# A change to a kernel

A Trainium2 kernel in raw Bass. Each change is traced through the code before it is run; then its result is given, and at the end why.

## The inputs

The reference program's inputs, by name, type and shape:

~~~text
L0_attn_x: float32 [16, 256, 128]
L0_attn_w_qkv: float32 [128, 384]
L0_attn_w_out: float32 [128, 128]
L0_attn_b_out: float32 [128]
L0_attn_proj: float32 [16, 8, 32]
L0_ffn_router_w: float32 [8, 128]
L0_ffn_router_b: float32 [8]
L0_ffn_temperature: float32 [1]
L0_ffn_wg: float32 [8, 128, 256]
L0_ffn_wp: float32 [8, 128, 256]
L0_ffn_wo: float32 [8, 256, 128]
~~~

## The kernel

This version passes the check below. Parts that the changes do not touch are left out, as marked.

~~~python
from contextlib import ExitStack
import concourse.bass as bass
from concourse import mybir
F32 = mybir.dt.float32
F32R = mybir.dt.float32r
I32 = mybir.dt.int32
ALU = mybir.AluOpType
ACT = mybir.ActivationFunctionType
AX_X = mybir.AxisListType.X
P = 128
LN_EPS = 1e-5
DEN_EPS = 1e-6
GATE_EPS = 1e-8
SINKHORN_ITERS = 3
SQRT_TABLE = "sqrt_and_others"
EXP_LN_TABLE = "natural_log_exp_and_others"
def build_program(nc, x, wqT, wkT, wv, w_out, b_out, proj, router_wT, router_b, temperature, w_expert, out):
    D = wv.shape[0]
    NT = x.shape[1] // D
    NB = NT // 2
    HEADS, F = 16, proj.shape[1]
    HD = D // HEADS
    E = router_wT.shape[1]
    FF = w_expert.shape[2] // 3
# ... lines 25 to 29 left out
    AUG = VC + HC
    TOPK = 2
    ST = 256
    SLOT_TILES = (NT * P * TOPK - E) // ST + E
# ... lines 34 to 47 stand in the diff
        def sem(name):
            return ctx.enter_context(nc.semaphore(name))
        ident = sb("ident", [P, P])
        ones = sb("ones", [P, P])
        earlier = sb("earlier", [P, P])
        head_of_row = sb("head_of_row", [P, HEADS])
        chunk_mask = sb("chunk_mask", [P, AUG])
        rank_of_expert = sb("rank_of_expert", [P, E])
# ... lines 56 to 64 stand in the diff
        proj_sb = sb("proj_sb", [P, F])
        proj_diag = sb("proj_diag", [P, HEADS, F])
        w_feat = sb("w_feat", [P, 2, FEAT])
# ... lines 68 to 73 left out
        moments = sb("moments", [P, NT, 2])
        std = sb("std", [P, NT])
        rstd = sb("rstd", [P, NT])
        shift = sb("shift", [P, NT])
# ... lines 78 to 88 left out
        W = NT * E
# ... lines 90 to 94 left out
        gate_exp, gates, rest = (sb(n, [P, W]) for n in ("gate_exp", "gates", "rest"))
        gate_sum, gate_inv, best_rank = (sb(n, [P, NT]) for n in ("gate_sum", "gate_inv", "best_rank"))
        top = [sb(f"top{k}", [P, NT]) for k in range(TOPK)]
# ... lines 98 to 104 stand in the diff
        tiles_f, tiles_end, first_slot = (sb(n, [P, E]) for n in ("tiles_f", "tiles_end", "first_slot"))
        slot_f = [sb(f"slot_f{k}", [P, NT]) for k in range(TOPK)]
        slot_i = [sb(f"slot_i{k}", [P, NT], I32) for k in range(TOPK)]
        past = sb("past", [P, SLOT_TILES, E])
# ... lines 109 to 123 stand in the diff
        x_landed = [sem(f"x_landed{g}") for g in range(NG)]
        feature_weights_landed, weights_landed, zeros_landed = (
            sem(n) for n in ("feature_weights_landed", "weights_landed", "zeros_landed"))
        zeros_set, consts_set, ident_set, chunk_mask_set = (
            sem(n) for n in ("zeros_set", "consts_set", "ident_set", "chunk_mask_set"))
        stats_done, moments_done, std_done, rstd_done, shift_done = (
            sem(n) for n in ("stats_done", "moments_done", "std_done", "rstd_done", "shift_done"))
        xn_by_dve, xn_by_act = sem("xn_by_dve"), sem("xn_by_act")
        xnT_ready, xnT_copied, scores_ready, base_added = (
            sem(n) for n in ("xnT_ready", "xnT_copied", "scores_ready", "base_added"))
        diag_ready, w_feat_ready, w_feat_copied = sem("diag_ready"), sem("w_feat_ready"), sem("w_feat_copied")
        xT_staged = [sem(f"xT_staged{i}") for i in range(2)]
        z_ready, z_negmax, z_shifted, feat_ready = (
            sem(n) for n in ("z_ready", "z_negmax", "z_shifted", "feat_ready"))
        v_ready, v_copied, kv_ready, kv_masked = (sem(n) for n in ("v_ready", "v_copied", "kv_ready", "kv_masked"))
        qT_ready, qT_copied, nd_ready, den_step, att_ready = (
            sem(n) for n in ("qT_ready", "qT_copied", "nd_ready", "den_step", "att_ready"))
        attT_ready, attT_copied, proj_ready, acc_added = (
            sem(n) for n in ("attT_ready", "attT_copied", "proj_ready", "acc_added"))
        route_step = sem("route_step")
        row_shifted, row_exped, row_summed, row_lned, row_normed = (
            sem(n) for n in ("row_shifted", "row_exped", "row_summed", "row_lned", "row_normed"))
        cols_in, col_maxed, col_summed, col_lned, col_normed, rows_in = (
            sem(n) for n in ("cols_in", "col_maxed", "col_summed", "col_lned", "col_normed", "rows_in"))
        gates_exped, mask_ready, counts_ready, slots_ready, experts_ready = (
# ... lines 149 to 162 stand in the diff
            return (j % 2) * NB + j // 2
        def by_tile(t):
            return t[:, :].rearrange("p (i e) -> p i e", e=E)
# ... lines 166 to 171 left out
        def late(v, n):
            return not isinstance(v, int) or v >= n
        def attend_early(engine, step):
            step(-1, -1, 1, back=False, tail=False, route=True)
            step(0, 0, 0, tail=False, route=True)
            for b in range(1, LOOP_FROM):
                step(b, b // 2, b % 2)
            with engine.Fori(LOOP_FROM // 2, EARLY // 2) as i:
                step(2 * i, i, 0)
                step(2 * i + 1, i, 1)
        def attend_late(step):
            for b in range(EARLY, NB + 1):
# ... lines 184 to 191 stand in the diff
            for k in range(LOOP):
                step(k // LOOP, k % LOOP)
            last = (SLOT_TILES - LOOP + 1) // LOOP
            with engine.Fori(1, last) as q:
                for r in range(LOOP):
                    step(q, r)
            for k in range(LOOP * last, SLOT_TILES):
                step(k // LOOP, k % LOOP)
        block = ctx.enter_context(nc.Block())
        @block.sync
        def _(sp):
            for g in range(NG):
                cols = slice(g * GROUP * D, (g + 1) * GROUP * D)
                sp.dma_start(acc[:, g * GROUP:(g + 1) * GROUP, :].rearrange("p j d -> p (j d)"),
                             x[:, cols]).then_inc(x_landed[g], 16)
            for dst, src in ((wv_sb[:, :], wv), (w_out_sb[:, :], w_out), (b_out_sb[:, :], b_out.broadcast_to([P, D])),
# ... lines 208 to 218 stand in the diff
                sp.wait_ge(v_ready, f - 1)
                cols = bass.ds(f * (2 * P), 2 * P)
                sp.dma_start(xT_stage[par][:, :], xnT[:, cols]).then_inc(xT_staged[par], 16)
            sp.wait_ge(xnT_copied, NG)
            with sp.Fori(LOOP_FROM // 2, EARLY // 2) as i:
# ... lines 224 to 237 stand in the diff
                if late(k, LOOP):
# ... lines 239 to 255 stand in the diff
            for i in range(2):
                sp.wait_ge(scattered[i], 16 * NT * TOPK // 2)
# ... lines 258 to 273 stand in the diff
            pool.memset(head_of_row[:, :], 1.0).then_inc(zeros_set, 1)
            pool.memset(earlier[:, :], 1.0).then_inc(zeros_set, 1)
# ... lines 276 to 289 stand in the diff
            pool.iota(rank_of_expert[:, :], pattern=[[-1, E]], base=E, channel_multiplier=0,
                      allow_small_or_imprecise_dtypes=True).then_inc(consts_set, 1)
            pool.iota(tile_number[:, :, :], pattern=[[1, SLOT_TILES], [0, E]], base=0, channel_multiplier=0,
                      allow_small_or_imprecise_dtypes=True).then_inc(consts_set, 1)
            pool.wait_ge(weights_landed, 16 * N_WEIGHTS)
            for g in range(NG):
# ... lines 296 to 335 stand in the diff
            def feature_weights():
                pe.wait_ge(diag_ready, 1)
                diag = proj_diag[:, :, :].rearrange("p h f -> p (h f)")
                pe.matmul(bank[2][:, :], wkT_sb[:, :], diag, start=True, stop=True).then_inc(w_feat_ready, 1)
                pe.matmul(bank[3][:, :], wqT_sb[:, :], diag, start=True, stop=True).then_inc(w_feat_ready, 1)
            def keep_warm(n, free_bank):
                for _ in range(n):
                    pe.matmul(bank[free_bank][:, 0:P], ones[:, :], ones[:, :], start=True, stop=True)
            def transposes(g):
                if g >= 2:
                    pe.wait_ge(xnT_copied, g - 1)
# ... lines 347 to 353 stand in the diff
                for t in range(GROUP):
                    j = g * GROUP + t
                    i = routing_tile(j)
                    mm = pe.matmul(bank[ROUTE_BANK][:, i * E:(i + 1) * E], xnT[:, j * P:(j + 1) * P],
                                   router_sb[:, :], start=True, stop=True)
                mm.then_inc(scores_ready, 1)
            pe.wait_ge(consts_set, CONSTS)
# ... lines 361 to 374 left out
            def z(n, f, f_half, par):
                if n == 0 and not isinstance(f, int):
                    pe.wait_ge(xT_staged[par], 16 * (f_half + par - LOOP_FROM // 2))
                if late(f, 1):
                    pe.wait_ge(z_shifted, 4 * f + n - 3)
                pe.matmul(bank[Z_BANK + n][:, :], xT(f, par, n % 2), w_feat[:, n // 2, :],
                          start=True, stop=True).then_inc(z_ready, 1)
            def v(f, par):
                if late(f, 1):
                    pe.wait_ge(v_copied, f)
                for h in range(2):
                    mm = pe.matmul(bank[V_BANK][:, h * P:(h + 1) * P], xT(f, par, h),
                                   wv_sb[:, :], start=True, stop=True)
                mm.then_inc(v_ready, 1)
            def kv(b, par):
# ... lines 390 to 393 left out
                if isinstance(b, int) and b == EARLY:
                    pe.wait_ge(y_copied, SLOT_TILES)
                for c in range(CH):
                    for h in range(2):
                        mm = pe.matmul(bank[KV_BANK][:, c * AUG:(c + 1) * AUG], feat[par][h][:, c * P:(c + 1) * P],
                                       v_aug[par][:, h, c, :], start=(h == 0), stop=(h == 1))
                mm.then_inc(kv_ready, 1)
            def qT(h, b, par, route):
# ... lines 402 to 404 left out
                elif h == 1:
                    pe.wait_ge(slots_ready, TOPK)
                    pe.wait_ge(qT_copied, 2 * b)
                elif late(b, 2):
                    pe.wait_ge(acc_added, b - 1)
                for c in range(CH):
                    mm = pe.transpose(bank[qT_bank(h, route)][:, c * P:(c + 1) * P],
                                      feat[par][2 + h][:, c * P:(c + 1) * P], ident[:, :])
                mm.then_inc(qT_ready, 1)
            def numden(b, par):
                pe.wait_ge(qT_copied, 2 * b + 2)
                pe.wait_ge(kv_masked, b + 1)
                for h in range(2):
                    for c in range(CH):
                        at = ND + (h * CH + c) * AUG
                        mm = pe.matmul(bank[KV_BANK][:, at:at + AUG], qT_sb[h][:, c * P:(c + 1) * P],
                                       kv_sb[par][:, c, :], start=True, stop=True)
                mm.then_inc(nd_ready, 1)
            def attention_T(b):
                pe.wait_ge(att_ready, b + 1)
                for h in range(2):
                    mm = pe.transpose(bank[V_BANK][:, (2 + h) * P:(3 + h) * P], att[:, h * P:(h + 1) * P],
                                      ident[:, :])
                mm.then_inc(attT_ready, 1)
            def project(b, last, route):
# ... lines 430 to 432 left out
                for h in range(2):
                    mm = pe.matmul(bank[QT_BANK][:, h * P:(h + 1) * P], attT[:, h * P:(h + 1) * P],
                                   w_out_sb[:, :], start=True, stop=True)
                mm.then_inc(proj_ready, 1)
            def route_link(n):
# ... lines 438 to 446 left out
                elif part == 2:
                    pe.wait_ge(row_normed, n // 5 + 1)
                    for h in range(2):
                        mm = pe.transpose(bank[ROUTE_BANK][:, h * P:(h + 1) * P], row_log[:, h * P:(h + 1) * P],
                                          ident[:, :])
                    mm.then_inc(cols_in, 1)
                elif part == 4:
                    pe.wait_ge(col_normed, n // 5 + 1)
                    for h in range(2):
                        mm = pe.transpose(bank[ROUTE_BANK][:, W + h * P:W + (h + 1) * P],
                                          col_log[:, h * P:(h + 1) * P], ident[:, :])
                    mm.then_inc(rows_in, 1)
            def step(b, b_half, par, front=True, back=True, tail=True, route=False):
                f, f_half, f_par = b + 1, b_half + par, 1 - par
                link = LINKS * f if route else None
                if front:
                    z(0, f, f_half, f_par)
                elif back:
                    keep_warm(6, ROUTE_BANK)
                if route:
                    route_link(link - 1)
                if front:
                    z(1, f, f_half, f_par)
                if route:
                    for n in range(3):
                        route_link(link + n)
                    z(2, f, f_half, f_par)
                    route_link(link + 3)
                    route_link(link + 4)
                    z(3, f, f_half, f_par)
                    route_link(link + 5)
                    route_link(link + 6)
                if front:
                    v(f, f_par)
                if back:
                    kv(b, par)
                if tail:
                    attention_T(b - 1)
                if not front and back:
                    keep_warm(3, ROUTE_BANK)
                if back:
                    qT(0, b, par, route)
                if front and not route:
                    z(2, f, f_half, f_par)
                if back:
                    qT(1, b, par, route)
                if route and back:
                    route_link(link + LINKS)
                if front and not route:
                    z(3, f, f_half, f_par)
                if tail:
                    project(b - 1, last=not back, route=route)
                if not front and back:
                    keep_warm(3, Z_BANK)
                if back:
                    numden(b, par)
            pe.wait_ge(xnT_copied, NG)
# ... lines 504 to 514 stand in the diff
                pe.wait_ge(xT_low_ready, k + 1)
                pe.wait_ge(w_low_ready, k + 1)
                if late(k, 2):
                    pe.wait_ge(hidden_ready, k - 1)
                for half in range(2):
                    for c in range(FC):
                        cols = slice(half * FF + c * P, half * FF + (c + 1) * P)
# ... lines 522 to 524 left out
                        mm = pe.matmul(to, w_low[par][:, cols], xT_high[par][:, :], start=False, stop=True)
                    mm.then_inc(up_ready, 1)
            def down(k, q, r):
                pe.wait_ge(hidden_ready, k + 1)
                if late(k, 2):
                    pe.wait_ge(y_copied, k - 1)
                for t in range(2):
                    for c in range(FC):
                        at = 2 * FF + c * D
                        mm = pe.matmul(bank[6 + r % 2][:, t * D:(t + 1) * D], hidden[r % 2][:, c, t * P:(t + 1) * P],
                                       w_tile[r][:, at:at + D], start=(c == 0), stop=(c == FC - 1))
                mm.then_inc(y_ready, 1)
# ... lines 537 to 542 left out
            pe.wait_ge(v_copied, EARLY + 1)
            pe.wait_ge(z_shifted, 4 * (EARLY + 1))
            pe.wait_ge(acc_added, EARLY - 1)
            pe.wait_ge(att_ready, EARLY)
# ... lines 547 to 552 left out
        def _(act):
# ... lines 554 to 557 left out
            act.wait_ge(consts_set, CONSTS)
            def root(g):
                act.wait_ge(moments_done, g + 1)
                tiles = slice(g * GROUP, (g + 1) * GROUP)
                act.activation(std[:, tiles], moments[:, tiles, 1], ACT.Sqrt, bias=eps_tile[:, :])\
                    .then_inc(std_done, 1)
# ... lines 564 to 570 stand in the diff
                act.wait_ge(xnT_ready, g + 1)
                act.copy(xnT[:, g * GROUP * P:(g + 1) * GROUP * P], bank[g % 2][:, :]).then_inc(xnT_copied, 1)
            for g in range(NG + 2):
                if g < NG:
                    root(g)
                if 1 <= g <= NG:
# ... lines 577 to 584 left out
            def features(n, f, par):
                act.wait_ge(z_shifted, 4 * f + n + 1)
# ... lines 587 to 608 left out
            def route_link(n):
                it, part = n // 5, n % 5
                if n == 5 * SINKHORN_ITERS:
                    act.wait_ge(rows_in, SINKHORN_ITERS)
# ... lines 613 to 626 left out
            def step(b, b_half, par, front=True, back=True, tail=True, route=False):
                f, f_par = b + 1, 1 - par
                link = LINKS * f if route else None
                def links(*slots):
                    for n in slots:
                        if route:
                            route_link(link + n)
                links(0)
                if front:
                    features(0, f, f_par)
                links(1, 2)
                if front:
                    features(1, f, f_par)
                links(3, 4)
                if route:
                    features(2, f, f_par)
                    links(5, 6, 7)
                if back:
                    copy_qT(0, b, route)
                if tail:
                    copy_attT(b - 1)
                if route:
                    copy_v(f, f_par)
                if back:
                    copy_qT(1, b, route)
                if front and not route:
                    copy_v(f, f_par)
                    features(2, f, f_par)
                if front:
                    features(3, f, f_par)
            attend_early(act, step)
            def rows_high(k, q, r):
                act.wait_ge(xT_ready, k + 1)
                if late(k, 2):
                    act.wait_ge(up_ready, 2 * k - 2)
                act.copy(xT_high[r % 2][:, :], bank[r % 2][:, 0:ST]).then_inc(xT_high_ready, 1)
            def weights_high(k, q, r):
                act.wait_ge(w_landed[r], 16 * (q + 1))
                act.copy(w_high[r % 2][:, :], w_tile[r][:, 0:2 * FF]).then_inc(w_high_ready, 1)
            def relu(k, q, r):
                act.wait_ge(up_ready, 2 * k + 1)
# ... lines 668 to 684 left out
        def _(dve):
            dve.memset(chunk_mask[:, :], 0.0).then_inc(chunk_mask_set, 1)
            dve.wait_ge(chunk_mask_set, 1)
            for m in range(HC):
                rows = slice(F * m, F * (m + 1))
                dve.memset(chunk_mask[rows, HD * m:HD * (m + 1)], 1.0).then_inc(chunk_mask_set, 1)
                dve.memset(chunk_mask[rows, VC + m:VC + m + 1], 1.0).then_inc(chunk_mask_set, 1)
            def statistics(g):
                dve.wait_ge(x_landed[g], 16)
                for t in range(GROUP):
                    ins = dve.bn_stats(stats[:, g * GROUP + t, :], acc[:, g * GROUP + t, :])
                ins.then_inc(stats_done, 1)
                dve.wait_ge(stats_done, g + 1)
                for t in range(GROUP):
                    ins = dve.bn_aggr(moments[:, g * GROUP + t, :], stats[:, g * GROUP + t, :])
                ins.then_inc(moments_done, 1)
            def normalise(g):
                tiles = slice(g * GROUP, (g + 1) * GROUP)
                dve.wait_ge(std_done, g + 1)
                dve.reciprocal(rstd[:, tiles], std[:, tiles]).then_inc(rstd_done, 1)
                dve.wait_ge(rstd_done, g + 1)
                dve.scalar_tensor_tensor(shift[:, tiles], moments[:, tiles, 0], -1.0, rstd[:, tiles],
# ... lines 707 to 713 stand in the diff
                if g < NG:
                    statistics(g)
                if g >= 1:
# ... lines 717 to 727 left out
            def z_shift(n, f):
# ... lines 729 to 731 left out
                dve.tensor_tensor(z_sb[n][:, :].rearrange("p (h f) -> p h f", f=F), args(n), wide(neg_max[n], F),
                                  ALU.add).then_inc(z_shifted, 1)
            def mask_kv(b, par):
# ... lines 735 to 737 left out
                dve.tensor_tensor(kv_sb[par][:, :, :], bank[KV_BANK][:, 0:CH * AUG].rearrange("p (c a) -> p c a", c=CH),
                                  over_tiles(chunk_mask, CH), ALU.mult).then_inc(kv_masked, 1)
            nd = bank[KV_BANK][:, ND:ND + 2 * CH * AUG].rearrange("p (c a) -> p c a", a=AUG)
            def denominators(b):
                dve.wait_ge(nd_ready, b + 1)
                dve.tensor_scalar(den[:, :, :], nd[:, :, VC:AUG], DEN_EPS, None, ALU.add).then_inc(den_step, 1)
            def invert(b):
                dve.wait_ge(den_step, 2 * b + 1)
                dve.reciprocal(inv_den[:, :, :], den[:, :, :]).then_inc(den_step, 1)
            def divide(b):
# ... lines 748 to 750 left out
                dve.tensor_tensor(att[:, :].rearrange("p (c m d) -> p c m d", c=2 * CH, m=HC),
                                  nd[:, :, 0:VC].rearrange("p c (m d) -> p c m d", m=HC),
                                  inv_den[:, :, :].unsqueeze(3).broadcast_to([P, 2 * CH, HC, HD]), ALU.mult)\
                    .then_inc(att_ready, 1)
            def add_projection(b):
                dve.wait_ge(proj_ready, b + 1)
                if not late(b, 1):
                    dve.wait_ge(base_added, 2 * NG)
# ... lines 759 to 774 stand in the diff
                ins.then_inc(route_step, 1)
                dve.wait_ge(route_step, own[0])
            def choose(k, values):
                settle(dve.tensor_reduce(top[k][:, :], by_tile(values), AX_X, ALU.max))
                settle(dve.tensor_tensor(by_tile(is_best), by_tile(values), wide(top[k], E), ALU.is_equal))
# ... lines 780 to 782 left out
            def route_link(n):
                it, part = n // 5, n % 5
                if n < 5 * SINKHORN_ITERS:
                    if part == 0:
                        if it == 0:
                            dve.wait_ge(scores_ready, NG)
# ... lines 789 to 800 left out
                    elif part == 1:
                        dve.wait_ge(row_exped, it + 1)
                        dve.tensor_reduce(row_sum[:, :], by_tile(row_exp), AX_X, ALU.add).then_inc(row_summed, 1)
# ... lines 804 to 811 left out
                    elif part == 4:
                        dve.wait_ge(col_lned, it + 1)
                        dve.tensor_scalar(col_log[:, :], bank[ROUTE_BANK][:, 0:W], col_negmax[:, :], col_ln[:, :],
                                          ALU.add, ALU.subtract).then_inc(col_normed, 1)
                elif n == 5 * SINKHORN_ITERS:
# ... lines 817 to 819 left out
                    settle(dve.reciprocal(gate_inv[:, :], gate_sum[:, :]))
                    settle(dve.tensor_tensor(by_tile(gates), by_tile(gate_exp), wide(gate_inv, E), ALU.mult))
                    choose(0, gates)
                elif n == 5 * SINKHORN_ITERS + 1:
                    settle(dve.scalar_tensor_tensor(rest[:, :], chosen[0][:, :], -4.0, gates[:, :], ALU.mult, ALU.add))
# ... lines 825 to 837 stand in the diff
                                       bank[ROUTE_BANK][:, W:2 * W].rearrange("p (i e) -> p i e", e=E)))
                settle(dve.tensor_tensor_scan(prefix[:, :, :].rearrange("p e i -> p (e i)"),
                                              scan_keep[:, :, :].rearrange("p e i -> p (e i)"),
                                              totals[:, :, :].rearrange("p e i -> p (e i)"), 0.0, ALU.mult, ALU.add))
                settle(dve.tensor_scalar(padded_i[:, :], prefix[:, :, NT - 1], float(ST - 1), None, ALU.add))
# ... lines 843 to 850 left out
                settle(dve.tensor_tensor(by_tile(position), bank[ROUTE_BANK][:, 0:W].rearrange("p (i e) -> p i e", e=E),
                                         start[:, :, :].rearrange("p e i -> p i e"), ALU.add))
                for k in range(TOPK):
                    settle(dve.tensor_tensor(picked[k][:, :], chosen[k][:, :], position[:, :], ALU.mult))
                    settle(dve.tensor_reduce(slot_f[k][:, :], by_tile(picked[k]), AX_X, ALU.add))
                    dve.tensor_copy(slot_i[k][:, :], slot_f[k][:, :]).then_inc(slots_ready, 1)
# ... lines 857 to 863 stand in the diff
                if divides:
                    denominators(b - 1)
                    invert(b - 1)
                    divide(b - 1)
                if front:
# ... lines 869 to 879 left out
                if front:
                    z_shift(1, f)
                if route:
# ... lines 883 to 894 stand in the diff
                    z_shift(2, f)
                if route:
                    route_link(link + 5)
                if front:
# ... lines 899 to 903 left out
                if back and route:
                    mask_kv(b, par)
# ... lines 906 to 913 stand in the diff
            dve.wait_ge(chunk_mask_set, 1 + 2 * HC)
            dve.wait_ge(consts_set, CONSTS)
            dve.wait_ge(weights_landed, 16 * N_WEIGHTS)
            settle(dve.tensor_scalar(temp_lim[:, :], temp_sb[:, :], 0.1, None, ALU.max))
            settle(dve.reciprocal(inv_temp[:, :], temp_lim[:, :]))
# ... lines 919 to 922 left out
            def rows_low(k, q, r):
                dve.wait_ge(xT_high_ready, k + 1)
                dve.tensor_tensor(xT_low[r % 2][:, :], bank[r % 2][:, 0:ST], xT_high[r % 2][:, :].bitcast(F32),
                                  ALU.subtract).then_inc(xT_low_ready, 1)
            def multiply(k, q, r):
                dve.wait_ge(relu_done, k + 1)
                dve.wait_ge(up_ready, 2 * k + 2)
                if late(k, 2):
                    dve.wait_ge(y_ready, k - 1)
                dve.tensor_tensor(hidden[r % 2][:, :, :].rearrange("p c s -> p (c s)"), bank[4 + r % 2][:, :],
# ... lines 933 to 959 stand in the diff
    import concourse.bacc as bacc
    from concourse.bass_utils import run_bass_kernel_spmd
    x = np.asarray(L0_attn_x)
    B, T, D = x.shape
    NT = B * T // P
    w_qkv = np.asarray(L0_attn_w_qkv)
    wg, wp, wo = (np.asarray(a) for a in (L0_ffn_wg, L0_ffn_wp, L0_ffn_wo))
    E, _, FF = wg.shape
# ... lines 968 to 989 left out
~~~

## The check

Each version is built for the chip and then run in the instruction-level simulator with its race detector on. The run must end, and the outputs must be finite and agree with the reference within bounds. A version can fail by a data race, a semaphore race, a deadlock, NaN or inf, wrong values, a read of memory that it has not written, or a refusal by the build. The simulator fills memory that was never written with NaN and refuses most reads of bytes that still belong to an earlier tile. The race detector takes semaphore waits and drains, with what follows from them, as order. Queue order serves between TensorE's matmuls and transposes, except in the row-tile case below; on another engine it does not order a compute instruction's write after an earlier compute instruction's read, whatever the distance. It also counts as data races, when nothing orders them, two engines on one PSUM bank and 32-partition quadrant, reads included; two matmuls from different row tiles of one tiling mode into one bank and quadrant; and two Pool instructions in which different Q7 cores both read or both write the same 16 partitions, the cores being counted from each operand's start partition. A wait on an engine's compute instruction covers its earlier compute instructions. Most reads of SBUF or PSUM bytes last written under another tensor's name are refused, padding included.

## Change 1, to the kernel above

~~~diff
--- before.py
+++ after.py
@@ -34,14 +34,18 @@
     LOOP = 6
     GROUP = 4
     NG = NT // GROUP
-    RING = 8
     BY_ACT = 2
     LOOP_FROM = 2
     LINKS = 8
-    LAST_LINKS = 3
-    EARLY = 8
-    slots_x = nc.dram_tensor("slots_x", [SLOT_TILES * ST, D], F32, kind="Internal").ap()
-    slots_y = nc.dram_tensor("slots_y", [SLOT_TILES * ST, D], F32, kind="Internal").ap()
+    LAST_LINKS = 2
+    EARLY = 12
+    PER_BATCH = 6
+    DX = D + 16
+    USED = D + 2
+    PLANES = 3
+    TOKENS = NT * P
+    slots_x = nc.dram_tensor("slots_x", [SLOT_TILES * ST, DX], F32, kind="Internal").ap()
+    rows_y = nc.dram_tensor("rows_y", [TOPK * TOKENS + P, D], F32, kind="Internal").ap()
     with ExitStack() as ctx:
         def sb(name, shape, dt=F32):
             return ctx.enter_context(nc.sbuf_tensor(name, shape, dt))
@@ -56,9 +60,9 @@
         tile_number = sb("tile_number", [P, SLOT_TILES, E])
         scan_keep = sb("scan_keep", [P, E, NT])
         eps_tile = sb("eps_tile", [P, 1])
-        zeros = sb("zeros", [P, 2 * D])
+        zeros = sb("zeros", [P, 2, DX])
         acc = sb("acc", [P, NT, D])
-        xn = sb("xn", [P, NT, D])
+        xn = sb("xn", [P, NT, DX])
         xnT = sb("xnT", [P, NT * P])
         wqT_sb, wkT_sb, wv_sb, w_out_sb = (sb(n, [P, D]) for n in ("wqT_sb", "wkT_sb", "wv_sb", "w_out_sb"))
         b_out_sb = sb("b_out_sb", [P, D])
@@ -98,7 +102,7 @@
         chosen = [sb(f"chosen{k}", [P, W]) for k in range(TOPK)]
         is_best, ranked, mask = (sb(n, [P, W]) for n in ("is_best", "ranked", "mask"))
         top_sum, top_inv = sb("top_sum", [P, NT]), sb("top_inv", [P, NT])
-        weight = [sb(f"weight{k}", [P, NT]) for k in range(TOPK)]
+        second_weight = sb("second_weight", [P, NT])
         totals, prefix, start = (sb(n, [P, E, NT]) for n in ("totals", "prefix", "start"))
         position, picked = sb("position", [P, W]), [sb(f"picked{k}", [P, W]) for k in range(TOPK)]
         padded_i, tiles_i = sb("padded_i", [P, E], I32), sb("tiles_i", [P, E], I32)
@@ -109,15 +113,15 @@
         expert_f = sb("expert_f", [P, SLOT_TILES])
         expert_i = sb("expert_i", [P, SLOT_TILES], I32)
         w_tile = [sb(f"w_tile{i}", [P, 3 * FF]) for i in range(LOOP)]
-        x_tile = [sb(f"x_tile{i}", [P, 2, D]) for i in range(2)]
+        x_tile = [sb(f"x_tile{i}", [P, 2, USED]) for i in range(LOOP)]
         w_high = [sb(f"w_high{i}", [P, 2 * FF], F32R) for i in range(2)]
         w_low = [sb(f"w_low{i}", [P, 2 * FF], F32R) for i in range(2)]
         xT_high = [sb(f"xT_high{i}", [P, ST], F32R) for i in range(2)]
         xT_low = [sb(f"xT_low{i}", [P, ST], F32R) for i in range(2)]
         gate_act = [sb(f"gate_act{i}", [P, FC * ST]) for i in range(2)]
         hidden = [sb(f"hidden{i}", [P, FC, ST]) for i in range(2)]
-        y_tile = [sb(f"y_tile{i}", [P, 2, D]) for i in range(2)]
-        y_back = sb("y_back", [P, RING, TOPK, D])
+        y_tile = [sb(f"y_tile{i}", [P, 2, D]) for i in range(LOOP)]
+        y_plane = [[sb(f"y_plane{k}_{i}", [P, GROUP * D]) for i in range(PLANES)] for k in range(TOPK)]
         bank = [ctx.enter_context(nc.psum_tensor(f"bank{i}", [P, 512], F32)) for i in range(8)]
         V_BANK, Z_BANK, QT_BANK, KV_BANK, ROUTE_BANK = 0, 1, 5, 6, 7
         ND = CH * AUG
@@ -149,14 +153,15 @@
             sem(n) for n in ("gates_exped", "mask_ready", "counts_ready", "slots_ready", "experts_ready"))
         scattered = [sem(f"scattered{i}") for i in range(2)]
         w_landed = [sem(f"w_landed{i}") for i in range(LOOP)]
-        rows_landed = [sem(f"rows_landed{i}") for i in range(2)]
-        y_stored = [sem(f"y_stored{i}") for i in range(2)]
+        rows_landed = [sem(f"rows_landed{i}") for i in range(LOOP)]
+        y_sent = [sem(f"y_sent{i}") for i in range(LOOP)]
+        meta_set, weights_set = sem("meta_set"), sem("weights_set")
         w_high_ready, w_low_ready, xT_high_ready, xT_low_ready = (
             sem(n) for n in ("w_high_ready", "w_low_ready", "xT_high_ready", "xT_low_ready"))
         xT_ready, up_ready, relu_done, hidden_ready, y_ready, y_copied = (
             sem(n) for n in ("xT_ready", "up_ready", "relu_done", "hidden_ready", "y_ready", "y_copied"))
-        gathered = [[sem(f"gathered{k}_{i}") for i in range(RING)] for k in range(TOPK)]
-        row_added = [sem(f"row{k}_added") for k in range(TOPK)]
+        planes_landed = [sem(f"planes_landed{i}") for i in range(PLANES)]
+        planes_added, group_added = sem("planes_added"), sem("group_added")
         out_stored = sem("out_stored")
         N_FEATURE_WEIGHTS, N_WEIGHTS = 4, 5
         def routing_tile(j):
@@ -184,8 +189,10 @@
                 step(b, b // 2, b % 2, front=b + 1 < NB, back=b < NB)
         def ahead(n, q, r):
             return LOOP * q + r + n, q + (r + n) // LOOP, (r + n) % LOOP
-        def before(q, r):
-            return LOOP // 2 * q + r // 2
+        def in_token_order(t, col):
+            return t[:, :, col].rearrange("p (n two) -> p two n", two=2)
+        def in_routing_order(t):
+            return t[:, :].rearrange("p (two n) -> p two n", two=2)
         def exists(k):
             return not isinstance(k, int) or k < SLOT_TILES
         def experts(engine, step):
@@ -208,11 +215,11 @@
                              (router_b_sb[:, :], router_b.broadcast_to([P, E])),
                              (temp_sb[:, :], temperature.broadcast_to([P, 1]))):
                 sp.dma_start(dst, src).then_inc(weights_landed, 16)
-            sp.wait_ge(zeros_set, 1)
+            sp.wait_ge(meta_set, 3)
             ZR = ST * SLOT_TILES // P
+            rows = slots_x.rearrange("(r p) d -> p r d", p=P)
             for r in range(0, ZR, 2):
-                rows = slots_x.rearrange("(p r) d -> p (r d)", p=P)
-                sp.dma_start(rows[:, r * D:(r + 2) * D], zeros[:, :]).then_inc(zeros_landed, 16)
+                sp.dma_start(rows[:, r:r + 2, :], zeros[:, :, :]).then_inc(zeros_landed, 16)
             def stage(f_half, par):
                 f = 2 * f_half + par
                 sp.wait_ge(z_ready, 4 * (f - 1))
@@ -224,14 +231,13 @@
                 stage(i, 1)
                 stage(i + 1, 0)
             expert_reg = sp.alloc_register("expert_reg")
-            ys = slots_y.rearrange("(k t p) d -> k p t d", t=2, p=P)
             xs = slots_x.rearrange("(k t p) d -> k p t d", t=2, p=P)
             def load_rows(k, q, r):
-                if late(k, 2):
-                    sp.wait_ge(xT_ready, k - 1)
-                sp.dma_start(x_tile[r % 2][:, :, :],
-                             xs[bass.ds(k, 1), :, :, :].rearrange("a p t d -> (a p) t d"))\
-                    .then_inc(rows_landed[r % 2], 16)
+                if late(k, LOOP):
+                    sp.wait_ge(y_sent[r], 2 * 16 * q)
+                sp.dma_start(x_tile[r][:, :, :],
+                             xs[bass.ds(k, 1), :, :, 0:USED].rearrange("a p t d -> (a p) t d"))\
+                    .then_inc(rows_landed[r], 16)
             def load_weights(k, q, r):
                 sp.reg_load(expert_reg, expert_i[0:1, bass.ds(k, 1)])
                 e = bass.ds(sp.snap(expert_reg, min_val=0, max_val=E - 1), 1)
@@ -239,17 +245,12 @@
                     sp.wait_ge(y_ready, k - LOOP + 1)
                 sp.dma_start(w_tile[r][:, :], w_expert[e, :, :].rearrange("a p n -> (a p) n"))\
                     .then_inc(w_landed[r], 16)
-            def store_tile(k, q, r):
-                sp.wait_ge(y_copied, k + 1)
-                sp.dma_start(ys[bass.ds(k, 1), :, :, :].rearrange("a p t d -> (a p) t d"),
-                             y_tile[r % 2][:, :, :]).then_inc(y_stored[r % 2], 16)
             def expert_step(q, r):
                 weights, rows = ahead(LOOP - 1, q, r), ahead(4, q, r)
                 if exists(weights[0]) and late(weights[0], LOOP):
                     load_weights(*weights)
                 if exists(rows[0]):
                     load_rows(*rows)
-                store_tile(*ahead(0, q, r))
             sp.wait_ge(experts_ready, 1)
             for k in range(LOOP):
                 load_weights(*ahead(k, 0, 0))
@@ -258,16 +259,38 @@
             for k in range(4):
                 load_rows(*ahead(k, 0, 0))
             experts(sp, expert_step)
-            for g in range(NG):
-                sp.wait_ge(row_added[TOPK - 1], GROUP * (g + 1))
+            for r in range(LOOP):
+                sp.wait_ge(y_sent[r], 2 * 16 * len(range(r, SLOT_TILES, LOOP)))
+            planes = rows_y[0:TOPK * TOKENS, :].rearrange("(k p j) d -> k p (j d)", k=TOPK, p=P)
+            def load_planes(g):
+                if g >= PLANES:
+                    sp.wait_ge(group_added, g - PLANES + 1)
+                cols = slice(g * GROUP * D, (g + 1) * GROUP * D)
+                for k in range(TOPK):
+                    sp.dma_start(y_plane[k][g % PLANES][:, :], planes[k, :, cols]).then_inc(planes_landed[g % PLANES], 16)
+            def store_group(g):
+                sp.wait_ge(group_added, g + 1)
                 sp.wait_ge(acc_added, GROUP // 2 * (g + 1))
                 cols = slice(g * GROUP * D, (g + 1) * GROUP * D)
                 sp.dma_start(out[:, cols], acc[:, g * GROUP:(g + 1) * GROUP, :].rearrange("p j d -> p (j d)"))\
                     .then_inc(out_stored, 16)
+            for g in range(PLANES):
+                load_planes(g)
+            for g in range(NG):
+                if g + PLANES < NG:
+                    load_planes(g + PLANES)
+                store_group(g)
             sp.wait_ge(out_stored, 16 * NG)
         @block.gpsimd
         def _(pool):
-            pool.memset(zeros[:, :], 0.0).then_inc(zeros_set, 1)
+            pool.memset(zeros[:, :, :], 0.0).then_inc(zeros_set, 1)
+            pool.wait_ge(zeros_set, 1)
+            for r in range(2):
+                pool.iota(zeros[:, r, D:D + 1].bitcast(I32), pattern=[[0, 1]], base=TOPK * TOKENS, channel_multiplier=1)\
+                    .then_inc(meta_set, 1)
+            pool.memset(xn[:, :, D:DX], 0.0).then_inc(zeros_set, 1)
+            pool.wait_ge(zeros_set, 2)
+            pool.iota(xn[:, :, D].bitcast(I32), pattern=[[1, NT]], base=0, channel_multiplier=NT).then_inc(meta_set, 1)
             pool.memset(ident[:, :], 0.0).then_inc(zeros_set, 1)
             pool.memset(eps_tile[:, :], LN_EPS).then_inc(consts_set, 1)
             pool.memset(ones[:, :], 1.0).then_inc(consts_set, 1)
@@ -276,14 +299,14 @@
             pool.memset(scan_keep[:, :, :], 1.0).then_inc(zeros_set, 1)
             for i in range(2):
                 pool.memset(v_aug[i][:, :, :, VC:AUG], 1.0).then_inc(consts_set, 1)
-            pool.wait_ge(zeros_set, 5)
+            pool.wait_ge(zeros_set, 6)
             pool.affine_select(out=ident[:, :], in_=ident[:, :], compare_op=ALU.not_equal, fill=1.0, base=0,
                                pattern=[[-1, P]], channel_multiplier=1).then_inc(ident_set, 1)
             pool.affine_select(out=head_of_row[:, :], in_=head_of_row[:, :], compare_op=ALU.is_ge, fill=0.0, base=0,
                                pattern=[[-HD, HEADS]], channel_multiplier=1).then_inc(zeros_set, 1)
             pool.affine_select(out=earlier[:, :], in_=earlier[:, :], compare_op=ALU.is_ge, fill=0.0, base=-1,
                                pattern=[[1, P]], channel_multiplier=-1).then_inc(consts_set, 1)
-            pool.wait_ge(zeros_set, 6)
+            pool.wait_ge(zeros_set, 7)
             pool.affine_select(out=head_of_row[:, :], in_=head_of_row[:, :], compare_op=ALU.is_ge, fill=0.0,
                                base=HD - 1, pattern=[[HD, HEADS]], channel_multiplier=-1).then_inc(ident_set, 1)
             pool.memset(scan_keep[:, :, 0:1], 0.0).then_inc(consts_set, 1)
@@ -296,40 +319,39 @@
                 tiles = acc[:, g * GROUP:(g + 1) * GROUP, :]
                 pool.wait_ge(xn_by_dve, g + 1)
                 pool.wait_ge(xn_by_act, g + 1)
-                pool.tensor_tensor(tiles, tiles, xn[:, g * GROUP:(g + 1) * GROUP, :], ALU.add)\
+                pool.tensor_tensor(tiles, tiles, xn[:, g * GROUP:(g + 1) * GROUP, 0:D], ALU.add)\
                     .then_inc(base_added, 1)
                 pool.wait_ge(base_added, 2 * g + 1)
                 pool.tensor_tensor(tiles, tiles, over_tiles(b_out_sb, GROUP), ALU.add).then_inc(base_added, 1)
             pool.wait_ge(zeros_landed, 16 * (ST * SLOT_TILES // P // 2))
+            pool.wait_ge(weights_set, TOPK)
             for k in range(TOPK):
                 pool.wait_ge(slots_ready, k + 1)
+                if k == 1:
+                    for i in range(2):
+                        pool.wait_ge(scattered[i], 16 * NT // 2)
+                    pool.iota(xn[:, :, D].bitcast(I32), pattern=[[1, NT]], base=TOKENS, channel_multiplier=NT)\
+                        .then_inc(meta_set, 1)
+                    pool.tensor_copy(in_token_order(xn, D + 1), in_routing_order(second_weight)).then_inc(meta_set, 1)
+                    pool.wait_ge(meta_set, 5)
                 for j in range(NT):
                     i = routing_tile(j)
                     n = k * NT + j
                     if n >= 2:
                         pool.wait_ge(scattered[n % 2], 16 * (n // 2))
+                    pool.wait_ge(z_shifted, 4 * LOOP_FROM + 4 * n // PER_BATCH)
                     pool.indirect_dma_start(slots_x, bass.IndirectOffsetOnAxis(slot_i[k][:, i:i + 1], 0),
                                             xn[:, j, :], None).then_inc(scattered[n % 2], 16)
-            def weights_low(k, q, r):
-                pool.wait_ge(w_high_ready, k + 1)
-                pool.tensor_tensor(w_low[r % 2][:, :], w_tile[r][:, 0:2 * FF], w_high[r % 2][:, :].bitcast(F32),
-                                   ALU.subtract).then_inc(w_low_ready, 1)
-            experts(pool, lambda q, r: weights_low(*ahead(0, q, r)))
-            pool.wait_ge(y_stored[0], 16 * ((SLOT_TILES + 1) // 2))
-            pool.wait_ge(y_stored[1], 16 * (SLOT_TILES // 2))
-            for j in range(NT):
-                i = routing_tile(j)
-                if j >= RING:
-                    pool.wait_ge(row_added[1], j - RING + 1)
-                for k in range(TOPK):
-                    if j >= 1:
-                        pool.wait_ge(gathered[k][(j - 1) % RING], 16 * ((j - 1) // RING + 1))
-                    pool.indirect_dma_start(y_back[:, j % RING, k, :], None, slots_y,
-                                            bass.IndirectOffsetOnAxis(slot_i[k][:, i:i + 1], 0))\
-                        .then_inc(gathered[k][j % RING], 16)
-            for k in range(TOPK):
-                for r in range(RING):
-                    pool.wait_ge(gathered[k][r], 16 * (NT // RING))
+            def send_rows(k, q, r):
+                pool.wait_ge(y_copied, k + 1)
+                for t in range(2):
+                    pool.indirect_dma_start(rows_y, bass.IndirectOffsetOnAxis(x_tile[r][:, t, D:D + 1].bitcast(I32), 0),
+                                            y_tile[r][:, t, :], None).then_inc(y_sent[r], 16)
+            experts(pool, lambda q, r: send_rows(*ahead(0, q, r)))
+            for g in range(NG):
+                pool.wait_ge(planes_landed[g % PLANES], 2 * 16 * (g // PLANES + 1))
+                pool.tensor_tensor(y_plane[0][g % PLANES][:, :], y_plane[0][g % PLANES][:, :],
+                                   y_plane[1][g % PLANES][:, :], ALU.add).then_inc(planes_added, 1)
         CONSTS = 8
         @block.tensor
         def _(pe):
@@ -347,7 +369,7 @@
                 pe.wait_ge(xn_by_dve, g + 1)
                 pe.wait_ge(xn_by_act, g + 1)
                 for t in range(GROUP):
-                    mm = pe.transpose(bank[g % 2][:, t * P:(t + 1) * P], xn[:, g * GROUP + t, :], ident[:, :])
+                    mm = pe.transpose(bank[g % 2][:, t * P:(t + 1) * P], xn[:, g * GROUP + t, 0:D], ident[:, :])
                 mm.then_inc(xnT_ready, 1)
             def router(g):
                 pe.wait_ge(xnT_copied, g + 1)
@@ -504,11 +526,11 @@
             pe.wait_ge(w_feat_copied, 2)
             attend_early(pe, step)
             def rows_T(k, q, r):
-                pe.wait_ge(rows_landed[r % 2], 16 * (before(q, r) + 1))
+                pe.wait_ge(rows_landed[r], 16 * (q + 1))
                 if late(k, 2):
                     pe.wait_ge(xT_low_ready, k - 1)
                 for t in range(2):
-                    mm = pe.transpose(bank[r % 2][:, t * P:(t + 1) * P], x_tile[r % 2][:, t, :], ident[:, :])
+                    mm = pe.transpose(bank[r % 2][:, t * P:(t + 1) * P], x_tile[r][:, t, 0:D], ident[:, :])
                 mm.then_inc(xT_ready, 1)
             def up(k, q, r):
                 par = r % 2
@@ -564,7 +586,7 @@
             def normalise(g):
                 act.wait_ge(shift_done, g + 1)
                 for j in range((g + 1) * GROUP - BY_ACT, (g + 1) * GROUP):
-                    ins = act.activation(xn[:, j, :], acc[:, j, :], ACT.Identity, bias=shift[:, j:j + 1],
+                    ins = act.activation(xn[:, j, 0:D], acc[:, j, :], ACT.Identity, bias=shift[:, j:j + 1],
                                          scale=rstd[:, j:j + 1])
                 ins.then_inc(xn_by_act, 1)
             def copy_xnT(g):
@@ -707,7 +729,7 @@
                                          ALU.mult, ALU.mult).then_inc(shift_done, 1)
                 for t in range(GROUP - BY_ACT):
                     j = g * GROUP + t
-                    ins = dve.tensor_scalar(xn[:, j, :], acc[:, j, :], moments[:, j, 0:1], rstd[:, j:j + 1],
+                    ins = dve.tensor_scalar(xn[:, j, 0:D], acc[:, j, :], moments[:, j, 0:1], rstd[:, j:j + 1],
                                             ALU.subtract, ALU.mult)
                 ins.then_inc(xn_by_dve, 1)
             for g in range(NG + 1):
@@ -759,16 +781,10 @@
                 tiles = acc[:, bass.ds(2 * b, 2), :]
                 dve.tensor_tensor(tiles, bank[QT_BANK][:, 0:2 * P].rearrange("p (t d) -> p t d", t=2), tiles, ALU.add)\
                     .then_inc(acc_added, 1)
-            def combine(g, k):
-                if k == 0:
-                    dve.wait_ge(acc_added, min((g + 1) * GROUP // 2, EARLY + g))
-                for j in range(g * GROUP, (g + 1) * GROUP):
-                    dve.wait_ge(gathered[k][j % RING], 16 * (j // RING + 1))
-                    if k == 1:
-                        dve.wait_ge(row_added[0], j + 1)
-                    i = routing_tile(j)
-                    dve.scalar_tensor_tensor(acc[:, j, :], y_back[:, j % RING, k, :], weight[k][:, i:i + 1],
-                                             acc[:, j, :], ALU.mult, ALU.add).then_inc(row_added[k], 1)
+            def combine(g):
+                dve.wait_ge(planes_added, g + 1)
+                tiles = acc[:, g * GROUP:(g + 1) * GROUP, :].rearrange("p j d -> p (j d)")
+                dve.tensor_tensor(tiles, y_plane[0][g % PLANES][:, :], tiles, ALU.add).then_inc(group_added, 1)
             own = [0]
             def settle(ins):
                 own[0] += 1
@@ -825,13 +841,16 @@
                     choose(1, rest)
                     dve.tensor_tensor(mask[:, :], chosen[0][:, :], chosen[1][:, :], ALU.add).then_inc(mask_ready, 1)
                 elif n == 5 * SINKHORN_ITERS + 2:
+                    share()
                     place()
-                elif n == 5 * SINKHORN_ITERS + 3:
-                    settle(dve.tensor_tensor(top_sum[:, :], top[0][:, :], top[1][:, :], ALU.add))
-                    settle(dve.tensor_scalar(top_sum[:, :], top_sum[:, :], GATE_EPS, None, ALU.add))
-                    settle(dve.reciprocal(top_inv[:, :], top_sum[:, :]))
-                    for k in range(TOPK):
-                        settle(dve.tensor_tensor(weight[k][:, :], top[k][:, :], top_inv[:, :], ALU.mult))
+            def share():
+                settle(dve.tensor_tensor(top_sum[:, :], top[0][:, :], top[1][:, :], ALU.add))
+                settle(dve.tensor_scalar(top_sum[:, :], top_sum[:, :], GATE_EPS, None, ALU.add))
+                settle(dve.reciprocal(top_inv[:, :], top_sum[:, :]))
+                dve.wait_ge(meta_set, 3)
+                dve.tensor_tensor(in_token_order(xn, D + 1), in_routing_order(top[0]), in_routing_order(top_inv), ALU.mult)\
+                    .then_inc(weights_set, 1)
+                dve.tensor_tensor(second_weight[:, :], top[1][:, :], top_inv[:, :], ALU.mult).then_inc(weights_set, 1)
             def place():
                 dve.wait_ge(counts_ready, 1)
                 settle(dve.tensor_copy(totals[:, :, :].rearrange("p e i -> p i e"),
@@ -857,7 +876,7 @@
                 settle(dve.tensor_tensor(past[:, :, :], tile_number[:, :, :], over_tiles(tiles_end, SLOT_TILES), ALU.is_ge))
                 settle(dve.tensor_reduce(expert_f[:, :], past[:, :, :], AX_X, ALU.add))
                 dve.tensor_scalar(expert_i[:, :], expert_f[:, :], float(E - 1), None, ALU.min).then_inc(experts_ready, 1)
-            def step(b, b_half, par, front=True, back=True, tail=True, route=False, group=None):
+            def step(b, b_half, par, front=True, back=True, tail=True, route=False, groups=()):
                 f = b + 1
                 link = LINKS * f if route else None
                 divides = tail and not (isinstance(b, int) and b == EARLY)
@@ -883,12 +902,10 @@
                     route_link(link + 3)
                 if back and not route:
                     mask_kv(b, par)
-                if group is not None:
-                    combine(group, 0)
+                for g in groups:
+                    combine(g)
                 if front:
                     z_max(2, f)
-                if group is not None:
-                    combine(group, 1)
                 if route:
                     route_link(link + 4)
                 if front:
@@ -906,8 +923,8 @@
                     for n in range(LAST_LINKS):
                         route_link(link + LINKS + n)
                 if tail:
-                    if group is not None:
-                        dve.wait_ge(row_added[TOPK - 1], (group + 1) * GROUP)
+                    if groups:
+                        dve.wait_ge(group_added, groups[-1] + 1)
                     add_projection(b - 1)
                 if front and not route:
                     z_shift(3, f)
@@ -933,27 +950,34 @@
                                   gate_act[r % 2][:, :], ALU.mult).then_inc(hidden_ready, 1)
             def copy_y(k, q, r):
                 dve.wait_ge(y_ready, k + 1)
+                if late(k, LOOP):
+                    dve.wait_ge(y_sent[r], 2 * 16 * q)
+                for t in range(2):
+                    ins = dve.tensor_scalar(y_tile[r][:, t, :], bank[6 + r % 2][:, t * D:(t + 1) * D],
+                                            x_tile[r][:, t, D + 1:D + 2], None, ALU.mult)
+                ins.then_inc(y_copied, 1)
+            def weights_low(k, q, r):
+                dve.wait_ge(w_high_ready, k + 1)
                 if late(k, 2):
-                    dve.wait_ge(y_stored[r % 2], 16 * before(q, r))
-                dve.tensor_copy(y_tile[r % 2][:, :, :].rearrange("p t d -> p (t d)"), bank[6 + r % 2][:, 0:2 * D])\
-                    .then_inc(y_copied, 1)
+                    dve.wait_ge(up_ready, 2 * k - 2)
+                dve.tensor_tensor(w_low[r % 2][:, :], w_tile[r][:, 0:2 * FF], w_high[r % 2][:, :].bitcast(F32),
+                                  ALU.subtract).then_inc(w_low_ready, 1)
             def expert_step(q, r):
                 if exists(ahead(2, q, r)[0]):
                     rows_low(*ahead(2, q, r))
+                    weights_low(*ahead(2, q, r))
                 if exists(ahead(1, q, r)[0]):
                     multiply(*ahead(1, q, r))
                 copy_y(*ahead(0, q, r))
-            rows_low(0, 0, 0)
-            rows_low(1, 0, 1)
+            for k in range(2):
+                rows_low(k, 0, k)
+                weights_low(k, 0, k)
             multiply(0, 0, 0)
             experts(dve, expert_step)
             def late_step(b, b_half, par, front, back):
-                group = b - EARLY - 1 if EARLY < b <= EARLY + NG else None
-                step(b, b_half, par, front=front, back=back, group=group)
+                groups = {EARLY + 2: (0, 1, 2), EARLY + 3: (3, 4, 5), EARLY + 4: (6, 7)}
+                step(b, b_half, par, front=front, back=back, groups=groups.get(b, ()))
             attend_late(late_step)
-            for g in range(NB - EARLY, NG):
-                combine(g, 0)
-                combine(g, 1)
 def kernel(L0_attn_x, L0_attn_w_qkv, L0_attn_w_out, L0_attn_b_out, L0_attn_proj, L0_ffn_router_w, L0_ffn_router_b,
            L0_ffn_temperature, L0_ffn_wg, L0_ffn_wp, L0_ffn_wo):
     import numpy as np
~~~

### Trace

1. The diff, hunk by hunk.
   - Constants: `RING` goes, `LAST_LINKS` 2, `EARLY` 12, `DX = D + 16`, `USED = D + 2`, `PLANES` 3. `slots_x` rows widen, and `rows_y` replaces `slots_y`.
   - Tensors: `zeros`, `xn`, `second_weight`, six `x_tile`, six `y_tile`, six `y_plane`; `y_back` goes.
   - Semaphores: `rows_landed` and `y_sent` by `LOOP`; `meta_set`, `weights_set`, `planes_landed`, `planes_added`, `group_added`.
   - Helpers `in_token_order` and `in_routing_order`.
   - SP: the zero fill carries metadata, `load_rows` waits `y_sent`, `store_tile` goes, planes are loaded and groups stored.
   - Pool: iotas, `zeros_set` counts 6 and 7, paced scatters, `send_rows`, plane adds; `weights_low` goes.
   - PE and ACT: slices `0:D` and `rows_T` on `x_tile[r]`.
   - DVE: `share`, `combine(g)`, scaling in `copy_y`, `weights_low`, `groups`.

2. Sizes. Groups run to 7, so NG=8, NT=32, NB=16, TOKENS=4096. Two P-wide halves fill W, so E=8. SLOT_TILES = 8184//256 + 8 = 39 and FF=256. SBUF grows per partition by 128 (`zeros`) + 2048 (`xn`) + 4192 (`x_tile`) + 4096 (`y_tile`) + 12288 (planes) − 8192 (`y_back`) − 128 (weights) = 14432 bytes. The full total cannot be formed from the printed lines.

3. Do the set-up counts agree? `zeros_set`: zeros 1, xn pad 2, then ident, head_of_row, earlier and scan_keep give 6, and the first head select gives 7. Both new waits match. `meta_set` reaches 3 after the two iotas into `zeros` and one into `xn`; each iota follows the wait on its memset. Increments 4 and 5 come after `pool.wait_ge(weights_set, TOPK)`, which follows DVE's wait for 3, and after the zero fill, which follows SP's wait for 3. No wait can be met by the wrong increment.

4. Are the metadata right? Token index is p*32 + j, and the planes use `"(k p j) d"`, row k*4096 + p*32 + j. Token order j = 2n + two pairs with routing index two*16 + n, which is `routing_tile(j)`. For k=1 the base is 4096, and Pool first waits for both `scattered` at 256, so the 32 earlier reads of `xn` are over. `meta_set` 5 covers both rewrites. `second_weight` is ordered by `weights_set`, and `top_inv` by `settle`. All 144 columns of `xn` are written before a scatter reads them.

5. Can the paced scatter stall? n=0 waits `z_shifted` 8; n=30 waits 28; n=63 waits 8 + 252//6 = 50. The early phase reaches 4*13 = 52. `share` and `place` run at link 17, which `LAST_LINKS = 2` still reaches (16 and 17). The pacing closes.

6. Expert ring. `load_rows(6)` waits `y_sent[0] >= 32`, both sends of tile 0. Those follow `y_copied`, which follows the DVE read of the weight and the PE transpose. A middle trip, q=3 r=1: SP loads tile 23 into slot 5 after `y_sent[5] >= 96`, three finished tiles (5, 11, 17). `copy_y(k)` waits the same count, so no next increment can slip in. Last counts: seven tiles for r=0 to 2, six for r=3 to 5, total 39. `rows_T` waits 16*(q+1) per slot. Operands are legal: PSUM input, an SBUF `[P,1]` fp32 scalar, SBUF output.

7. Does `weights_low` on DVE deadlock? For k+2 it needs `w_high_ready` k+3 and `up_ready` 2k+2, which is `up(k)`. It does not need `multiply(k+1)`, which DVE issues after it. The ACT and PE step orders are left out, but no printed wait closes a cycle. `w_low` reuse is held by `up_ready`; `w_tile` reuse follows through `y_ready`.

8. Is `combine` ordered with `add_projection` now that the `acc_added` wait is gone? At b=16, combine(7) touches tiles 28 to 31 and add_projection(14) wrote 28 and 29 in step 15. Before combine, `invert(15)` waits `den_step` 31, an increment of the denominators instruction issued after that addition. A wait on an engine's compute instruction covers its earlier compute instructions, so it is ordered. add_projection(15) then waits `group_added` 8. Steps 14 and 15 have the same `den_step` wait.

9. Planes. load_planes(3) waits `group_added` 1, released in step 14. Plane 5 waits 3, still step 14; planes 6 and 7 wait 4 and 5, in step 15. The stores before them need `acc_added` at most 8. No cycle. A plane slot has only its own two loads in flight, and Pool waits 32*(g//3+1), so the shared semaphore is safe. Group 7 stores after `acc_added` 16.

10. What does `rows_y` receive from padding slots? The fill writes `base=TOPK * TOKENS, channel_multiplier=1` into column D for both r. Every unfilled slot at partition p names row 8192+p. Within one indirect DMA the rows are unique, so the Trainium skill's warning (DMA: Bandwidth & Descriptors) about repeated indices inside one DMA is met. Across DMAs they repeat: 39*256 − 8192 = 1792 padding slots share 128 dummy rows, an average of 14 writers each.

11. Are those writers ordered? `send_rows` waits only `y_copied, k + 1`, then issues t=0 and t=1 with no wait between. In a wholly padded tile both name all rows 8192 to 8319. Between tiles, `copy_y` waits `y_sent[r]` of tile k−6 only, so tile k−1 may still be in flight. A hand count: with 1792 padding slots against at most 8*255 = 2040 in partly filled tiles, a fully empty tile is not forced. Yet 78 DMAs share 128 rows with fourteen padding hits each on average, so neighbours collide for any ordinary routing.

12. Does queue order help? The Trainium skill (DMA: Bandwidth & Descriptors, two DMAs through the same engine are not ordered) gives only the completion semaphore as order. No wait on `y_sent` separates t=0 from t=1, or tile k from k−1. The old `slots_x` scatter also leaves n and n−1 unordered, but its slots are all distinct, so its passing does not clear a repeated row. The dummy rows are never read, so values stay right; the collision is write against write only. Whether the detector resolves indirect rows is not shown.

13. Weighing. Values, counts, waits and liveness close. The one open place is the dummy rows of `rows_y`: unordered DRAM writes to the same bytes, harmless to the result but a data race by the stated rule. The forecast is a data race in `send_rows`, with real doubt about whether the detector follows the indices of an indirect write.

Verdict before the run: it fails with a data race (chance of passing: 45 in 100).

### Result

The version failed with a data race.

~~~text
RaceCondition: Single-core race (core 0)
WRITE(rows_y) without proper synchronization with prior op WRITE(rows_y) that updates y_sent5 to 48, but this WRITE only waited on y_sent5 >= 32. Both are SDMA packets (numbered per (queue, engine) ring, over the whole run, in the order their producers registered them): prior is packet #86 on SWDGE queue 0 (qPoolDynamic) engine 14; current is packet #87 on SWDGE queue 0 (qPoolDynamic) engine 14: same ring (engine 14), but no packet from #86 up to (not including) #87 carries DMB or WB, and a bit on the later packet itself orders nothing before it. Remedy: DMB or WB on the earlier packet (or one [cut]
Prior Instruction I-997 :  PL DMACopy out=[dt.float32@rows_y_set:[[128, 8320], [1, 128]]] in=[dt.float32@y_tile5_set:[[256, 128], [1, 128]], dt.int32@x_tile5_set+128:[[260, 128], [1, 1]], R[Pool_last_index_995]] queue=qPoolDynamic mode=Copy oob_is_err=True cce_op=AluOpType.bypass single_packet=False ant_dge_precooked=False  update:S[y_sent5]+=16
Current Instruction I-1000 :  PL DMACopy out=[dt.float32@rows_y_set:[[128, 8320], [1, 128]]] in=[dt.float32@y_tile5_set+128:[[256, 128], [1, 128]], dt.int32@x_tile5_set+258:[[260, 128], [1, 1]], R[Pool_last_index_998]] queue=qPoolDynamic mode=Copy oob_is_err=True cce_op=AluOpType.bypass single_packet=False ant_dge_precooked=False  update:S[y_sent5]+=16
~~~

## Trying a fix

Step 11 found this: `y_sent5` to 48 is `t=0` of tile 11 (`r=5`, `q=1`), and its `t=1` has waited only for 32. Packets #86 and #87 hit a shared dummy row. Every send needs the previous one's completion, between tiles too; the message's end is cut.

~~~diff
--- before.py
+++ after.py
@@ -345,5 +345,9 @@
             def send_rows(k, q, r):
                 pool.wait_ge(y_copied, k + 1)
+                if late(k, 1):
+                    pool.wait_ge(y_sent[r - 1], 2 * 16 * (q + min(r, 1)))
                 for t in range(2):
+                    if t == 1:
+                        pool.wait_ge(y_sent[r], 2 * 16 * q + 16)
                     pool.indirect_dma_start(rows_y, bass.IndirectOffsetOnAxis(x_tile[r][:, t, D:D + 1].bitcast(I32), 0),
                                             y_tile[r][:, t, :], None).then_inc(y_sent[r], 16)
~~~

Each write of `rows_y` now follows the full count of the one before: 32*q + 16 between halves, and 32*(q + 1), or 32*q on `y_sent[5]` when `r` is 0, between tiles. Each awaited send was issued earlier by Pool, so no cycle arises, and no memory is added. The remaining risk is a second fault in the plane loads or `combine`, which this run may not have reached. Chance of passing: 83 in 100.

The patched version passed the check.

The run confirms that the two waits are enough for the check; nothing was run on a chip. They add more order than needed: all 78 sends now go one at a time, so the overlap between sends is given up. The cause's "Every send needs the previous one's completion" holds only for sends that share a row; a distinct dummy row for every padding slot, with a longer `rows_y`, would need no wait between sends. The one `zeros` tile that now feeds every fill DMA cannot supply such rows unchanged.

## Why change 1 failed

The deciding rule, from the message and the DMA page, is that packets of one ring are not ordered in their writes. Before the change `store_tile` wrote each tile to its own rows of `slots_y`, so no two stores shared a byte. On a chip the overlapping rows are never read: `planes` takes `rows_y[0:TOPK * TOKENS, :]`. Only the checker objects.

The trace in hindsight. The forecast was right. Steps 10 to 12 decided it. Step 11's "neighbours collide for any ordinary routing" rested on a guess about routing; the message confirms one pair, of tile 11. Step 12's doubt, whether indirect rows are resolved, is answered by where the report falls: tile 0 already has two sends with no wait between them, yet the first pair named is of tile 11, so the detector seems to follow the rows. Step 7 rested on left-out ACT and PE orders; the patched version's pass shows no deadlock there.

To carry over. When two scatters can be in flight together, check that they name no destination row in common, dummy rows for padding included, or that a completion wait separates them; distinct rows within each DMA are not enough.
